# A stencil stage, two transformer layers and a gated response head

A Trainium2 kernel in raw Bass, and a series of changes to it. Each change is traced through the code, then its result is given.

The kernel runs one program on each engine in a single block, and every order between engines is a counted semaphore. Pool and DVE form stencil products, from which DVE writes `X`; then for each of two layers `project` walks four groups of four batches. In it, or for the first groups just before it, DVE normalizes into `xn`, PE transposes into `P`, ACT evacuates into `xT`, PE projects, and ACT and DVE split the queries and keys into three bf16 parts that SP stores and gathers back into `QS` and `KS`. Slot 0 or 1 of `xn`, `xT` and the PSUM banks is picked by `g % 2`, so group 2 reuses what group 0 used. Attention and the feed-forward part follow, and a response head closes the kernel.

## The inputs

The reference program's inputs, by name, type and shape:

~~~text
x: float32 [16, 128, 128]
condB_dt: float32 [16]
itok_B_34_63: int32 [16]
fside_Bx16xSxS_0: float32 [16, 16, 128, 128]
condB_gatescore: float32 [16]
condB_safetyscore: float32 [16]
mask_Bx1xSxS_bk0: bool [16, 1, 128, 128]
L0_cond_A_grid: float32 [2, 128, 128]
L0_cond_B_grid: float32 [3, 128, 128]
L1_cond_W_ada: float32 [128, 256]
L1_cond_b_ada: float32 [256]
L1_cond_Wq: float32 [128, 128]
L1_cond_bq: float32 [128]
L1_cond_Wk: float32 [128, 128]
L1_cond_bk: float32 [128]
L1_cond_Wv: float32 [128, 128]
L1_cond_bv: float32 [128]
L1_cond_Wo: float32 [128, 128]
L1_cond_bo: float32 [128]
L1_cond_W1: float32 [128, 512]
L1_cond_b1: float32 [512]
L1_cond_W2: float32 [512, 128]
L1_cond_b2: float32 [128]
L1_cond_g2: float32 [128]
L1_cond_beta2: float32 [128]
L2_cond_Wq: float32 [128, 128]
L2_cond_bq: float32 [128]
L2_cond_Wk: float32 [128, 128]
L2_cond_bk: float32 [128]
L2_cond_Wv: float32 [128, 128]
L2_cond_bv: float32 [128]
L2_cond_Wo: float32 [128, 128]
L2_cond_bo: float32 [128]
L2_cond_W1: float32 [128, 512]
L2_cond_b1: float32 [512]
L2_cond_W2: float32 [512, 128]
L2_cond_b2: float32 [128]
L2_cond_gamma1: float32 [128]
L2_cond_beta1: float32 [128]
L2_cond_gamma2: float32 [128]
L2_cond_beta2: float32 [128]
L3_cond_U: float32 [128, 32]
L3_cond_V: float32 [128, 32]
L3_cond_safety_bias: float32 [128]
L3_cond_gate_w1: float32 [32, 128]
L3_cond_gate_b1: float32 [32]
L3_cond_gate_w2: float32 [1, 32]
L3_cond_gate_b2: float32 [1]
L3_cond_resp_w: float32 [128, 32]
L3_cond_resp_b: float32 [128]
~~~

## The kernel

This version passes the check below. Parts that the changes do not touch are left out, as marked.

~~~python
from contextlib import ExitStack
import numpy as np
import concourse.bass as bass
from concourse import mybir
F32 = mybir.dt.float32
BF16 = mybir.dt.bfloat16
I32 = mybir.dt.int32
U32 = mybir.dt.uint32
U8 = mybir.dt.uint8
ALU = mybir.AluOpType
ACT = mybir.ActivationFunctionType
AX = mybir.AxisListType
ds = bass.ds
B, S, D, H, DH, FF = 16, 128, 128, 16, 8, 512
GB = 4
NG = B // GB
GW = GB * D
PR = H // 2
HU = H // 2
UW = HU * S
NU = 2 * B
R = 32
NF = FF // 128
SLOTS = 8
HROWS = SLOTS * DH
TOK = B * S
LN_EPS = 1e-5
GS_EPS = 1e-8
NEG = -1e30
ISQ = float(DH) ** -0.5
MAGIC = 0x5F3759DF
C_ID, C_PD1, C_ND1, C_HD2, C_CAUS, C_FREQ, C_PHASE, C_QUART, C_GSM = 0, 128, 256, 384, 512, 640, 641, 642, 643
C_ALL = C_GSM + 2 * R
V_BADA, V_G2, V_BETA2, V_B1, V_GA1, V_BE1, V_GA2, V_BE2, V_B1B = 0, 2, 3, 4, 8, 9, 10, 11, 12
V_ALL = 16
# ... lines 36 to 59 left out
def build(nc, a, out):
    ctx = ExitStack()
    with ctx:
        def sb(name, shape, dt=F32):
            return ctx.enter_context(nc.sbuf_tensor(name, shape, dt))
        def sem(name):
            return ctx.enter_context(nc.semaphore(name))
        X = sb("X", [128, B, D])
        V = sb("V", [128, B, D])
        CTX = sb("CTX", [128, B, D])
        QS = sb("QS", [128, PR, TOK], BF16)
        KS = sb("KS", [128, PR, 2, TOK], BF16)
        FS = sb("FS", [128, 4, HU, S])
        VP = sb("VP", [128, 2, H, 32])
        MSK = sb("MSK", [128, B, S], BF16)
        CST = sb("CST", [128, C_ALL])
        IDB = sb("IDB", [128, 128], BF16)
        CAUS = sb("CAUS", [128, 128], BF16)
        WQK = sb("WQK", [128, 2, 2, D])
        WV = sb("WV", [128, 2, D])
        WO = sb("WO", [128, 2, D])
        W1 = sb("W1", [128, 2, FF])
        W2 = sb("W2", [128, 2, NF, D])
        VR = sb("VR", [32, 128])
        VRP = sb("VRP", [4, 128])
        VRT = sb("VRT", [4, 128])
        COL = sb("COL", [128, V_ALL])
        BQK = sb("BQK", [128, 4])
        BVB = sb("BVB", [128, 2, D])
        BOB = sb("BOB", [128, 2, D])
        B2B = sb("B2B", [128, 2, D])
        CB = sb("CB", [128, 2, D])
        DTB = sb("DTB", [128, B])
        GATE = sb("GATE", [128, B])
        SAFE = sb("SAFE", [128, B])
        MOD = sb("MOD", [128, B])
        GB2 = sb("GB2", [128, 1])
        ADA = sb("ADA", [128, 2, B])
        MV = sb("MV", [128, B, 2])
        ST6 = sb("ST6", [128, B, 6])
        RS = sb("RS", [128, B])
        NMR = sb("NMR", [128, B])
        NT = sb("NT", [128, B])
        NI = sb("NI", [128, B], I32)
        NY = sb("NY", [128, B])
        MX = sb("MX", [128, 4, HU])
        RSUM = sb("RSUM", [128, H])
        RM = sb("RM", [128, D])
# ... lines 108 to 110 left out
        DUM = sb("DUM", [128, 8])
        SM = sb("SM", [128, 64])
        WORK = sb("WORK", [128, 8320])
        P = ctx.enter_context(nc.psum_tensor("P", [128, 8, 512], F32))
        QKD = nc.dram_tensor("qk_parts", (2, 2, 3, 128, TOK), BF16, kind="Internal").ap()
# ... lines 116 to 130 left out
        def early(at, *shape, buf=V[:, :, :].rearrange("p b d -> p (b d)")):
            v = buf[:, at:at + int(np.prod(shape))]
            if len(shape) == 1:
                return v
            names = " ".join(f"d{i}" for i in range(len(shape)))
            return v.rearrange(f"p ({names}) -> p {names}", **{f"d{i}": n for i, n in enumerate(shape)})
        EMB = early(0, 8, B)
        TI = early(128, B).bitcast(I32)
        WADA = early(144, 2 * D)
        LW = early(400, D)
        WQ0 = early(528, 2, 2, D)
        MU8 = early(1040, B * S // 4).bitcast(U8).rearrange("q (b k) -> q b k", b=B)
        GRID = sb("GRID", [128, 5, D])
        GRT = sb("GRT", [128, 3, D])
# ... lines 145 to 148 left out
        LR = sb("LR", [128, R])
        late = FS[:, :, :, :].rearrange("p a h k -> p (a h k)")
        UT = early(0, 2, D, buf=late)
        BST = early(256, D, buf=late)
# ... lines 153 to 155 left out
        RWT = sb("RWT", [R, D])
        AF = work(0, 2, GW)
# ... lines 158 to 165 left out
        SE = work(0, 4, HU, S)
# ... lines 167 to 173 left out
        pl = work(8192, 2, 16)
        ld_const, ld_vec, ld_w, ld_gs, ld_mask, ld_row = (sem(f"ld_{n}") for n in ("const", "vec", "w", "gs", "mask", "row"))
        f_landed = [sem(f"f_landed{g}") for g in range(NG)]
        fs_landed = [sem(f"fs_landed{k}") for k in range(5)]
        gs_dot, gs_norm, gs_step, gs_chain = sem("gs_dot"), sem("gs_norm"), sem("gs_step"), sem("gs_chain")
        su_pe, su_dve, su_act = sem("setup_pe"), sem("setup_dve"), sem("setup_act")
        zeros_set, mask_set, vrp_turned = sem("zeros_set"), sem("mask_set"), sem("biases_turned")
        s_prod, s_fT, s_fTp, s_H, s_U, s_df, s_stage, s_x0 = (sem(n) for n in (
            "stencil_products", "f_transposed", "fT_products", "H_ready", "U_ready", "df_ready", "stage_ready", "x_ready"))
        stats_st, stats_done, newton = sem("stats_st"), sem("stats_done"), sem("newton")
        p_norm, p_T, p_xT, p_back, p_nat, p_q, p_qf, p_r, p_q2, p_q3, p_v = (sem(n) for n in (
            "normed", "transposed", "xT_ready", "x_back", "x_natural", "qkv_ready", "qk_evacuated", "qk_rest", "qk_second",
            "qk_third", "v_ready"))
        parts_out = [sem("parts_out0"), sem("parts_out1")]
# ... lines 188 to 200 left out
        GS = R // 2
        N_CONST = 5 * 16
        N_VEC = 16 * 16
        N_STACK = 12 * 16
        N_GS = 3 * 16
        N_W = 14 * 16
        N_ROW = 10 * 16
        block = ctx.enter_context(nc.Block())
        @block.sync
        def _(sp):
            sp.dma_start(CST[:, :], a["consts"]).then_inc(ld_const, 16)
            sp.dma_start(GRID[:, 0:2, :], a["L0_cond_A_grid"].rearrange("c x y -> x c y")).then_inc(ld_const, 16)
            sp.dma_start(GRID[:, 2:5, :], a["L0_cond_B_grid"].rearrange("c x y -> x c y")).then_inc(ld_const, 16)
            sp.dma_start(DTB[:, :], a["condB_dt"][None, :].to_broadcast([128, B])).then_inc(ld_const, 16)
            sp.dma_start(TI, a["itok_B_34_63"][None, :].to_broadcast([128, B])).then_inc(ld_const, 16)
            for g in range(NG):
                sp.dma_start(fS[:, g, :].rearrange("p (b y) -> p b y", b=GB),
                             a["x"][GB * g:GB * g + GB].rearrange("b x y -> x b y")).then_inc(f_landed[g], 16)
            sp.dma_start(MU8.bitcast(I32), a["mask_Bx1xSxS_bk0"].rearrange("b o q k -> q b (o k)")).then_inc(ld_mask, 16)
            vecs = [("L1_cond_b_ada", V_BADA, 2), ("L1_cond_g2", V_G2, 1), ("L1_cond_beta2", V_BETA2, 1), ("L1_cond_b1", V_B1, 4),
                    ("L2_cond_gamma1", V_GA1, 1), ("L2_cond_beta1", V_BE1, 1), ("L2_cond_gamma2", V_GA2, 1),
                    ("L2_cond_beta2", V_BE2, 1), ("L2_cond_b1", V_B1B, 4)]
            for name, at, n in vecs:
                sp.dma_start(VR[at:at + n, :], a[name].rearrange("(n d) -> n d", n=n)).then_inc(ld_vec, 16)
            sp.dma_start(GB1[:, :], a["L3_cond_gate_b1"][:, None], allow_slow_non_contiguous=True).then_inc(ld_vec, 16)
# ... lines 226 to 239 left out
            for l in range(2):
                n = f"L{l + 1}_cond_"
                sp.dma_start(BVB[:, l, :], a[n + "bv"][None, :].to_broadcast([128, D])).then_inc(ld_row, 16)
                sp.dma_start(BOB[:, l, :], a[n + "bo"][None, :].to_broadcast([128, D])).then_inc(ld_row, 16)
                sp.dma_start(B2B[:, l, :], a[n + "b2"][None, :].to_broadcast([128, D])).then_inc(ld_row, 16)
            sp.dma_start(CB[:, 0, :], a["L3_cond_resp_b"][None, :].to_broadcast([128, D])).then_inc(ld_row, 16)
            sp.dma_start(CB[:, 1, :], a["L3_cond_safety_bias"][None, :].to_broadcast([128, D])).then_inc(ld_row, 16)
            sp.dma_start(GATE[:, :], a["condB_gatescore"][None, :].to_broadcast([128, B])).then_inc(ld_row, 16)
            sp.dma_start(SAFE[:, :], a["condB_safetyscore"][None, :].to_broadcast([128, B])).then_inc(ld_row, 16)
            for u in range(6):
                for rows in (slice(0, 64), slice(64, 128)):
                    dst = FS[rows, u, :, :] if u < 4 else FS2[rows, u - 4, :, :]
                    sp.dma_start(dst, a["fside_Bx16xSxS_0"][u // 2, HU * (u % 2):HU * (u % 2) + HU, rows, :].rearrange("h q k -> q h k"))\
                      .then_inc(fs_landed[min(u, 4)], 16)
            sp.dma_start(gsb[:, 0, 0, :], a["L3_cond_U"]).then_inc(ld_gs, 16)
            sp.dma_start(gsb[:, 0, 1, :], a["L3_cond_V"]).then_inc(ld_gs, 16)
            sp.dma_start(LR[:, :], a["L3_cond_resp_w"]).then_inc(ld_gs, 16)
            def stacks(l):
                def parts(g):
                    sp.wait_ge(p_q3, 2 * (NG * l + g + 1))
                    for m in range(2):
                        sp.dma_start(QKD[l, m, :, :, g * GW:(g + 1) * GW].rearrange("s r t -> r s t"), qp[:, g % 2, m, :, :])\
                          .then_inc(parts_out[g % 2], 16)
                def gather(g, some=range(6)):
                    cols = slice(g * GW, (g + 1) * GW)
                    if g == 0:
                        if l == 0:
                            sp.wait_ge(zeros_set, 4)
                        else:
                            sp.wait_ge(a_qk, NU)
                    sp.wait_ge(parts_out[g % 2], 32 * ((NG // 2) * l + g // 2 + 1))
                    if (l or g) and 0 in some:
                        sp.wait_ge(stacks_in, N_STACK * (NG * l + g))
                    for k in some:
                        h2, part = k // 3, k % 3
                        s0, n = ((0, 3), (3, 3), (6, 2))[part]
                        rows = slice(64 * h2 + DH * s0, 64 * h2 + DH * (s0 + n))
                        sp.dma_start(QS[rows, :, cols],
                                     QKD[l, 0, part:part + 1, 64 * h2:64 * h2 + 64, cols].rearrange("s (d r) t -> s d r t", r=PR)
                                     .to_broadcast([n, DH, PR, GW])).then_inc(stacks_in, 16)
                        sp.dma_start(KS[rows, :, h2, cols],
                                     QKD[l, 1, 0:n, 64 * h2:64 * h2 + 64, cols].rearrange("s (d r) t -> s d r t", r=PR)).then_inc(stacks_in, 16)
                parts(0)
                parts(1)
# ... lines 284 to 297 left out
            def bias_in(i, c):
                sp.wait_ge(a_add, 4 * i + c - 3)
                for rows in (slice(0, 64), slice(64, 128)):
                    src = a["fside_Bx16xSxS_0"][ds(2 * i + c // 2, 1), HU * (c % 2):HU * (c % 2) + HU, rows, :]
                    sp.dma_start(FS[rows, c, :, :], src.rearrange("b h q k -> q (b h) k")).then_inc(fs_landed[c], 16)
# ... lines 303 to 311 left out
        def _(pool):
            def products():
                for g in range(NG):
                    par = g % 2
                    f4 = fS[:, g, :].rearrange("p (b y) -> p b y", b=GB)
                    pool.wait_ge(f_landed[g], 16)
                    if g >= 2:
                        pool.wait_ge(s_df, g - 1)
                    for dst, m in ((AF, 0), (BFv, 2)):
                        pool.tensor_tensor(dst[:, par, :].rearrange("p (b y) -> p b y", b=GB), f4,
                                           GRID[:, m:m + 1, :].to_broadcast([128, GB, D]), ALU.mult).then_inc(s_prod, 1)
            pool.wait_ge(ld_const, N_CONST)
            products()
            vp5 = VP[:, :, :, :].rearrange("k p (r h2) (w e) -> k (p r) h2 w e", h2=2, w=2)
            pool.memset(VP[:, :, :, :], 0.0).then_inc(zeros_set, 1)
            pool.wait_ge(zeros_set, 1)
            for h2 in range(2):
                pool.memset(vp5[:, :, h2, h2, DH:DH + 1], 1.0).then_inc(mask_set, 1)
                pool.wait_ge(mask_set, h2 + 1)
            pool.tensor_scalar(CAUS[:, :], CST[:, C_CAUS:C_CAUS + 128], 1.0, 0.0, ALU.mult, ALU.add).then_inc(zeros_set, 1)
            pool.wait_ge(zeros_set, 2)
            pool.wait_ge(ld_mask, 16)
            pool.tensor_scalar(MSK[:, :, :], MU8, NEG, 0.0, ALU.mult, ALU.add).then_inc(mask_set, 1)
            pool.wait_ge(mask_set, 3)
            pool.memset(KS[0:64, :, 1, :].bitcast(U32), 0).then_inc(zeros_set, 1)
            pool.wait_ge(zeros_set, 3)
            pool.memset(KS[64:128, :, 0, :].bitcast(U32), 0).then_inc(zeros_set, 1)
            def pad_v(l, b, par):
                u = NU * l
                pool.wait_ge(a_pv, u + 2 * b - 2)
                src = V[:, ds(b, 1), :].rearrange("k o (r e) -> k (o r) e", r=PR)
                for h2 in range(2):
                    pool.tensor_copy(vp5[:, PR * par:PR * par + PR, h2, h2, 0:DH], src[:, :, DH * h2:DH * h2 + DH]).then_inc(a_vp, 1)
            def pad_first(l, b):
                src = V[:, b, :].rearrange("k (r e) -> k r e", r=PR)
                for h2 in range(2):
                    pool.tensor_copy(vp5[:, PR * b:PR * b + PR, h2, h2, 0:DH], src[:, :, DH * h2:DH * h2 + DH]).then_inc(a_vp, 1)
            def shift(u, c):
                pool.wait_ge(a_max, u + 1)
                pool.tensor_tensor(SE[:, c, :, :], SE[:, c, :, :],
                                   MX[:, c, :, None].to_broadcast([128, HU, S]), ALU.subtract).then_inc(a_sub, 1)
            pool.wait_ge(zeros_set, 4)
            pool.wait_ge(p_v, NG)
            pad_first(0, 0)
            pad_first(0, 1)
            def gs_turn(k, par):
                s, d = gsb[:, par, :, :], gsb[:, 1 - par, :, :]
                pool.wait_ge(gs_mask, k + 1)
                pool.tensor_tensor(gpr[:, :, :], gcm[:, :, 1:R], s[:, :, 0:1].to_broadcast([128, 2, R - 1]), ALU.mult).then_inc(gs_pool, 1)
                pool.wait_ge(gs_inv, 2 * k + 1)
                pool.tensor_tensor(d[:, :, R - 1], s[:, :, 0], gws[:, 6:8], ALU.mult).then_inc(gs_pool, 1)
                pool.wait_ge(gs_inv, 2 * k + 2)
                pool.wait_ge(gs_pool, 3 * k + 1)
                pool.tensor_tensor(gpr[:, :, :], gpr[:, :, :], gws[:, 8:10, None].to_broadcast([128, 2, R - 1]), ALU.mult).then_inc(gs_pool, 1)
                pool.wait_ge(gs_pool, 3 * k + 3)
                pool.tensor_tensor(d[:, :, 0:R - 1], s[:, :, 1:R], gpr[:, :, :], ALU.subtract).then_inc(gs_step, 1)
            def slot(i, c):
                if c % 2 == 0 and (not isinstance(i, int) or 2 <= 2 * i + (c - 2) // 2 < B):
                    pad_v(0, 2 * i + (c - 2) // 2, ((c - 2) // 2) % 2)
                if c % 2 == 0 and (not isinstance(i, int) or 0 < 4 * i + c <= NU):
                    gs_turn(2 * i + c // 2 - 1, (c // 2 + 1) % 2)
                if not isinstance(i, int) or 4 * i + c < NU:
                    shift(4 * i + c, c)
# ... lines 375 to 384 left out
            def slot1(i, c):
                b = 2 * i + (c - 2) // 2
                if c % 2 == 0 and (not isinstance(i, int) or 0 < 4 * i + c <= NU):
                    gs_turn(GS + 2 * i + c // 2 - 1, (c // 2 + 1) % 2)
                if c % 2 == 0 and (not isinstance(i, int) or 2 <= b < B):
                    pad_v(1, b, ((c - 2) // 2) % 2)
# ... lines 391 to 397 left out
        def _(pe):
            mm, tr = nc.tensor.matmul, nc.tensor.transpose
            pe.wait_ge(ld_const, N_CONST)
            for m in range(3):
                ins = tr(P[:, 5, 128 * m:128 * m + 128], GRID[:, (1, 3, 4)[m], :], ident)
# ... lines 403 to 411 left out
            def vectors():
                pe.wait_ge(ld_vec, N_VEC)
                tr(P[:, 7, 0:R], LW[0:R, :], ident[0:R, 0:R])
                tr(P[:, 7, 64:64 + V_ALL], VR[0:V_ALL, :], ident[0:V_ALL, 0:V_ALL])
                pe.wait_ge(vrp_turned, 1)
                tr(P[:, 7, 128:132], VRT[0:4, :], ident[0:4, 0:4]).then_inc(su_pe, 1)
                pe.wait_ge(su_dve, 2)
                for m in range(2):
                    ins = mm(P[:, 6, B * m:B * m + B], WADA[:, 128 * m:128 * m + 128], EMB[:, 7, :], start=True, stop=True)
                ins.then_inc(su_pe, 1)
# ... lines 422 to 443 left out
            def project(l):
                pe.wait_ge(ld_w, N_W)
                def turn(g):
                    n, par = NG * l + g + 1, g % 2
                    pe.wait_ge(p_norm, n)
                    if g >= 2:
                        pe.wait_ge(p_xT, n - 2)
                        if l == 0:
                            pe.wait_ge(p_nat, g - 1)
                    for j in range(GB):
                        ins = tr(P[:, par, D * j:D * j + D], xn[:, par, j, :], ident)
                    ins.then_inc(p_T, 1)
                if l == 0:
                    pe.wait_ge(s_fTp, 3 * NG)
                    pe.wait_ge(s_U, NG)
                else:
                    pe.wait_ge(m_g, NF * NG)
                turn(0)
                for g in range(NG):
                    n, par = NG * l + g + 1, g % 2
                    if g + 1 < NG:
                        turn(g + 1)
                    if g == 1:
                        pe.wait_ge(*((m_t, NG) if l else (s_stage, NG)))
                    elif g == 0 and l:
                        pe.wait_ge(m_t, NG - 1)
                    elif g == 0:
                        pe.wait_ge(su_act, 8)
                    pe.wait_ge(p_xT, n)
                    if l == 0:
                        for j in range(GB):
                            ins = tr(P[:, par, D * j:D * j + D], xT[:, par, D * j:D * j + D], ident)
                        ins.then_inc(p_back, 1)
                    if g >= 2:
                        pe.wait_ge(p_qf, 4 * (n - 2))
                        pe.wait_ge(p_v, n - 2)
                    for m in range(2):
                        mm(P[:, 2 + 2 * par + m, :], WQK[:, l, m, :], xT[:, par, :], start=True, stop=True).then_inc(p_q, 1)
                    for j in range(GB):
                        ins = mm(P[:, 6 + par, D * j:D * j + D], xT[:, par, D * j:D * j + D], WV[:, l, :], start=True, stop=True)
                    ins.then_inc(p_q, 1)
            def attention(l):
                base = NU * l
                def scores(u, i, c):
                    if l or not isinstance(u, int) or u >= 2:
                        pe.wait_ge(a_add, u - 1)
                    b = 2 * i + c // 2
                    if c == 0:
                        pe.wait_ge(stacks_in, N_STACK * (NG * l + 1 + i // 2))
                    for k in range(2):
                        bank = P[:, 2 * (c % 2) + k, :]
                        mask = CAUS[:, None, :] if l else MSK[:, ds(b, 1), :]
                        mm(bank, IDB[:, :], mask.to_broadcast([128, 4, S]), start=True, stop=False, skip_group_check=True)
                        for r in range(2):
                            pr = 4 * (c % 2) + 2 * k + r
                            ins = mm(bank[:, 256 * r:256 * r + 256], QS[:, pr, ds(b * S, S)], KS[:, pr, :, ds(b * S, S)],
                                     start=False, stop=(r == 1), skip_group_check=True)
                    ins.then_inc(a_qk, 1)
                def gs_dots(k, i, c):
                    if isinstance(k, int) and k == 0:
                        pe.wait_ge(ld_gs, N_GS)
                    else:
# ... lines 506 to 513 left out
                def transposes(u, c):
                    pe.wait_ge(a_exp, u + 1)
                    if l or not isinstance(u, int) or u:
                        pe.wait_ge(a_pT, u)
                    for hh in range(HU):
                        ins = tr(P[:, 4 + hh // 4, S * (hh % 4):S * (hh % 4) + S], SE[:, c, hh, :], ident)
                    ins.then_inc(a_T, 1)
# ... lines 521 to 543 left out
                    def live(lag):
                        return not isinstance(i, int) or 0 <= 4 * i + c - lag < NU
# ... lines 546 to 575 left out
            def turn_context(l, g):
                pe.wait_ge(a_ctx, B * l + GB * (g + 1))
                if g >= 2:
                    pe.wait_ge(o_cT, NG * l + g - 1)
                for j in range(GB):
                    ins = tr(P[:, g % 2, D * j:D * j + D], CTX[:, GB * g + j, :], ident)
                ins.then_inc(o_T, 1)
# ... lines 583 to 590 left out
            def feed_forward(l):
                def turn(g):
                    n = NG * l + g + 1
                    pe.wait_ge(m_n, n)
                    if g >= 2:
                        pe.wait_ge(m_hT, n - 2)
                    for j in range(GB):
                        ins = tr(P[:, g % 2, D * j:D * j + D], cS[:, g % 2, j, :], ident)
                    ins.then_inc(m_T, 1)
# ... lines 600 to 656 left out
            for l in range(2):
                project(l)
                if l == 0:
                    pe.wait_ge(mask_set, 3)
                    pe.wait_ge(zeros_set, 4)
                pe.wait_ge(p_v, NG * (l + 1))
                pe.wait_ge(p_qf, 4 * NG * (l + 1))
                attention(l)
                feed_forward(l)
            def turn(g):
                pe.wait_ge(m_x, NG + g + 1)
                if g == 1:
                    pe.wait_ge(rm_dve, 5)
                if g >= 2:
                    pe.wait_ge(r_hT, g - 1)
                for j in range(GB):
                    ins = tr(P[:, g % 2, D * j:D * j + D], X[:, GB * g + j, :], ident)
                ins.then_inc(r_T, 1)
            def gate(g):
                pe.wait_ge(r_h1, g + 1)
                mm(P[:, 6 + g % 2, 0:GB], W2G[:, :].to_broadcast([R, 128]), pl[0:R, g % 2, 4:4 + GB], start=True, stop=True).then_inc(r_g2, 1)
# ... lines 678 to 696 left out
        def _(act):
            af = nc.scalar.activation
            act.wait_ge(ld_const, N_CONST)
            af(IDB[:, :], ident, ACT.Copy).then_inc(su_act, 1)
            act.wait_ge(su_dve, 1)
# ... lines 702 to 704 left out
            act.wait_ge(ld_vec, N_VEC)
            af(VRT[:, :].rearrange("n (h d r) -> n h d r", h=2, d=DH),
               VRP[:, :].rearrange("n (r h d) -> n h d r", h=2, d=DH), ACT.Copy).then_inc(vrp_turned, 1)
            act.wait_ge(ld_w, N_W)
            for l in range(2):
                for m in range(2):
                    af(WQK[:, l, m, :].rearrange("k (h d r) -> k h d r", h=2, d=DH),
                       WQ0[:, l, m, :].rearrange("k (r h d) -> k h d r", h=2, d=DH), ACT.Copy).then_inc(su_act, 1)
            act.wait_ge(su_pe, 3)
            act.wait_ge(su_dve, 3)
# ... lines 715 to 717 left out
            def project(l):
                def evac(g):
                    n, par = NG * l + g + 1, g % 2
                    act.wait_ge(p_T, n)
                    if g >= 2:
                        act.wait_ge(p_q, 3 * (n - 2))
                    if l == 0:
                        for j in range(GB):
                            b = GB * g + j
                            ins = af(xT[:, par, D * j:D * j + D], P[:, par, D * j:D * j + D], ACT.Identity,
                                     bias=ADA[:, 1, b:b + 1], scale=ADA[:, 0, b:b + 1])
                    else:
                        ins = af(xT[:, par, :], P[:, par, :], ACT.Identity, bias=COL[:, V_BE1:V_BE1 + 1],
                                 scale=COL[:, V_GA1:V_GA1 + 1])
                    ins.then_inc(p_xT, 1)
                evac(0)
                for g in range(NG):
                    n, par = NG * l + g + 1, g % 2
                    if g + 1 < NG:
                        evac(g + 1)
                    if n == 1:
                        act.wait_ge(s_stage, NG)
                    for m in range(2):
                        act.wait_ge(p_q, 3 * (n - 1) + m + 1)
                        if m == 0 and g >= 2:
                            act.wait_ge(p_q3, 2 * (n - 2))
                            act.wait_ge(parts_out[par], 32 * (2 * l + g // 2))
                        for dst in (qf[:, par, m, :], qp[:, par, m, 0, :]):
                            af(dst, P[:, 2 + 2 * par + m, :], ACT.Identity, bias=BQK[:, 2 * l + m:2 * l + m + 1],
                               scale=ISQ if m == 0 else 1.0).then_inc(p_qf, 1)
                    for m in range(2):
                        act.wait_ge(p_r, 2 * (n - 1) + m + 1)
                        af(qp[:, par, m, 1, :], qr[:, m, :], ACT.Copy).then_inc(p_q2, 1)
            def attention(l):
                base = NU * l
                def gs_norm_of(u):
                    act.wait_ge(gs_mask, u + 1)
                    af(gws[:, 2:4], gcm[:, :, 0], ACT.Ln).then_inc(gs_log, 1)
                    act.wait_ge(gs_log, u + 1)
                    af(gws[:, 0:2], gws[:, 2:4], ACT.Exp, scale=0.5).then_inc(gs_norm, 1)
                def exps(u, c):
                    act.wait_ge(a_add if l else a_sub, u + 1)
                    af(SE[:, c, :, :], SE[:, c, :, :], ACT.Exp).then_inc(a_exp, 1)
                def evac(u, c):
                    act.wait_ge(a_T, u + 1)
                    if isinstance(u, int) and u == base:
                        act.wait_ge(parts_out[0], 32 * (NG // 2) * (l + 1))
                    if l or not isinstance(u, int) or u >= 2:
                        act.wait_ge(a_pv, u - 1)
                    af(pT[:, c % 2, :, :].rearrange("p h k -> p (h k)"), P[:, 4:6, :].rearrange("p a k -> p (a k)"), ACT.Copy).then_inc(a_pT, 1)
                def context(b, par):
                    act.wait_ge(a_pv, base + 2 * b + 2)
                    af(cs[:, par, :], P[:, 6, 0:2 * S], ACT.Copy).then_inc(a_cs, 1)
                def slot(i, c):
                    def live(lag):
                        return not isinstance(i, int) or 0 <= 4 * i + c - lag < NU
                    u = base + 4 * i + c
                    if c % 2 == 0 and live(1):
                        gs_norm_of(GS * l + 2 * i + c // 2 - 1)
                    if live(3):
                        evac(u - 3, (c - 3) % 4)
                    if live(1):
                        exps(u - 1, (c - 1) % 4)
                    if c % 2 and live(5):
                        context(2 * i + (c - 5) // 2, ((c - 5) // 2) % 2)
                act.preload_act_table_set("natural_log_exp_and_others")
                for k in range(8):
                    slot(k // 4, k % 4)
                with act.Fori(2, B // 2) as i:
                    for c in range(4):
                        slot(i, c)
                for k in range(NU, NU + 6):
                    slot(k // 4, k % 4)
                    if k < NU + 3:
                        out_projection(l, k - NU)
                out_projection(l, NG - 1)
            def out_projection(l, g):
                act.wait_ge(o_T, NG * l + g + 1)
                if g >= 2:
                    act.wait_ge(o_wo, NG * l + g - 1)
                af(cT[:, g % 2, :], P[:, g % 2, :], ACT.Copy).then_inc(o_cT, 1)
            def feed_forward(l):
                sc, bi, b1 = ((V_G2, V_BETA2, V_B1), (V_GA2, V_BE2, V_B1B))[l]
                def evac(g):
                    n = NG * l + g + 1
                    act.wait_ge(m_T, n)
                    if g >= 2:
                        act.wait_ge(m_f, NF * (n - 2))
                    af(cT[:, g % 2, :], P[:, g % 2, :], ACT.Identity, bias=COL[:, bi:bi + 1], scale=COL[:, sc:sc + 1]).then_inc(m_hT, 1)
# ... lines 807 to 822 left out
            af(MOD[:, :], SAFE[:, :], ACT.Sigmoid).then_inc(su_act, 1)
            def evac(g):
                act.wait_ge(r_T, g + 1)
                if g >= 2:
                    act.wait_ge(r_m, g - 1)
                    act.wait_ge(r_pl, g - 1)
                af(cT[:, g % 2, :], P[:, g % 2, :], ACT.Copy).then_inc(r_hT, 1)
# ... lines 830 to 843 left out
        def _(dve):
            v = nc.vector
            chain = [0]
            def link(ins):
                chain[0] += 1
                ins.then_inc(su_chain, 1)
                dve.wait_ge(su_chain, chain[0])
            dve.wait_ge(ld_const, N_CONST)
            link(v.tensor_copy(EMB[:, 0, :], TI))
            link(v.tensor_scalar(EMB[:, 1, :], EMB[:, 0, :], 40.0, None, ALU.mult))
# ... lines 854 to 867 left out
            def four(t):
                return t.rearrange("p (b y) -> p b y", b=GB)
            def stats(src, b):
                v.bn_stats(ST6[:, b, :], src[:, b, :]).then_inc(stats_done, 1)
            newton_at = [0]
            def rstd(k, half):
                def nl(ins):
                    newton_at[0] += 1
                    ins.then_inc(newton, 1)
                    dve.wait_ge(newton, newton_at[0])
                h = slice(half * B // 2, (half + 1) * B // 2)
                dve.wait_ge(stats_done, B * (k - 1) + (half + 1) * B // 2)
                me, mo, se, so = ST6[:, h, 1], ST6[:, h, 4], ST6[:, h, 2], ST6[:, h, 5]
                mean2, dev, r, x, g0, y = MV[:, h, 0], MV[:, h, 1], RS[:, h], NT[:, h], NI[:, h], NY[:, h]
                nl(v.tensor_tensor(dev, me, mo, ALU.subtract))
                nl(v.tensor_tensor(r, se, so, ALU.add))
                nl(v.scalar_tensor_tensor(dev, dev, 0.25, dev, ALU.mult, ALU.mult))
                nl(v.tensor_scalar(r, r, 1.0 / D, LN_EPS, ALU.mult, ALU.add))
                nl(v.tensor_tensor(x, r, dev, ALU.add))
                nl(v.tensor_scalar(g0, x.bitcast(I32), 1, None, ALU.arith_shift_right))
                nl(v.tensor_scalar(y.bitcast(I32), g0, -1.0, float(MAGIC), ALU.mult, ALU.add))
                nl(v.tensor_tensor(mean2, me, mo, ALU.add))
                for _ in range(3):
                    nl(v.tensor_tensor(r, y, y, ALU.mult))
                    nl(v.scalar_tensor_tensor(r, r, -0.5, x, ALU.mult, ALU.mult))
                    nl(v.scalar_tensor_tensor(y, r, 1.5, y, ALU.add, ALU.mult))
                nl(v.scalar_tensor_tensor(NMR[:, h], mean2, -0.5, y, ALU.mult, ALU.mult))
            def normed(dst, src, g, done):
                for j in range(GB):
                    b = GB * g + j
                    ins = v.tensor_scalar(dst[:, g % 2, j, :], src[:, b, :], NY[:, b:b + 1], NMR[:, b:b + 1], ALU.mult, ALU.add)
                ins.then_inc(done, 1)
            def vectors():
                dve.wait_ge(su_pe, 2)
                v.tensor_copy(W1T[:, :], P[:, 7, 0:R])
                v.tensor_copy(COL[:, :], P[:, 7, 64:64 + V_ALL]).then_inc(su_chain, 1)
                chain[0] += 1
                for m in range(2):
                    v.tensor_scalar(BQK[:, m:4:2], P[:, 7, 128 + m:132:2], 1.0 if m else ISQ, None, ALU.mult)
                dve.wait_ge(su_chain, chain[0])
                v.tensor_scalar(COL[:, V_BADA:V_BADA + 1], COL[:, V_BADA:V_BADA + 1], 1.0, None, ALU.add).then_inc(su_dve, 1)
            def stencil_products(g):
                par = g % 2
                dve.wait_ge(s_fT, g + 1)
                if g >= 2:
                    dve.wait_ge(s_df, g - 1)
                for m in (2, 0, 1):
                    v.tensor_tensor(four(fT[:, par, m, :]), four(P[:, par, :]), GRT[:, m:m + 1, :].to_broadcast([128, GB, D]), ALU.mult).then_inc(s_fTp, 1)
            def subtract_flux(g):
                par = g % 2
                dve.wait_ge(s_H, g + 1)
                dve.wait_ge(s_prod, 2 * g + 2)
                v.tensor_tensor(AF[:, par, :], AF[:, par, :], P[:, 2 + par, :], ALU.subtract).then_inc(s_U, 1)
            stencil_products(0)
            stencil_products(1)
            subtract_flux(0)
            for g in range(NG):
                par = g % 2
                if g == NG - 1:
                    vectors()
                    rstd(1, 0)
                    dve.wait_ge(s_df, NG - 1)
                    normed(xn, X, 0, p_norm)
                dve.wait_ge(s_df, g + 1)
                for j in range(GB):
                    b = GB * g + j
                    ins = v.scalar_tensor_tensor(X[:, b, :], P[:, 4 + par, D * j:D * j + D],
                                                 DTB[:, b:b + 1], fS[:, g, D * j:D * j + D], ALU.mult, ALU.add)
                ins.then_inc(s_stage, 1)
                if g + 1 < NG:
                    subtract_flux(g + 1)
                dve.wait_ge(s_stage, g + 1)
                v.tensor_scalar(X[:, GB * g:GB * g + GB, :], X[:, GB * g:GB * g + GB, :], 0.0, None, ALU.max).then_inc(s_x0, 1)
                dve.wait_ge(s_x0, g + 1)
                if g + 2 < NG:
                    stencil_products(g + 2)
                for j in range(GB):
                    stats(X, GB * g + j)
            def project(l):
                def later_groups():
                    rstd(2 * l + 1, 1)
                    for g in range(2, NG):
                        dve.wait_ge(p_T, NG * l + g - 1)
                        normed(xn, X, g, p_norm)
                if l == 0:
                    normed(xn, X, 1, p_norm)
                    later_groups()
                elif -1 < 0:
                    later_groups()
                if l == 0:
                    dve.wait_ge(ld_row, N_ROW)
                    dve.wait_ge(mask_set, 3)
                    dve.wait_ge(su_act, 8)
                for g in range(NG):
                    par, n = g % 2, NG * l + g + 1
                    grp = slice(GB * g, GB * g + GB)
                    if l == 0:
                        dve.wait_ge(p_back, n)
                        v.tensor_tensor(X[:, grp, :], four(P[:, par, :]), BOB[:, 0:1, :].to_broadcast([128, GB, D]), ALU.add).then_inc(p_nat, 1)
                    for m in range(2):
                        dve.wait_ge(p_qf, 4 * (n - 1) + 2 * m + 2)
                        if n > 1:
                            dve.wait_ge(p_q3, 2 * (n - 2) + m + 1)
                        v.tensor_tensor(qr[:, m, :], qf[:, par, m, :], qp[:, par, m, 0, :], ALU.subtract).then_inc(p_r, 1)
                    dve.wait_ge(p_q, 3 * n)
                    v.tensor_tensor(V[:, grp, :], four(P[:, 6 + par, :]), BVB[:, l:l + 1, :].to_broadcast([128, GB, D]), ALU.add).then_inc(p_v, 1)
                    for m in range(2):
                        dve.wait_ge(p_q2, 2 * (n - 1) + m + 1)
                        v.tensor_tensor(qp[:, par, m, 2, :], qr[:, m, :], qp[:, par, m, 1, :], ALU.subtract).then_inc(p_q3, 1)
                    if l and g == -1:
                        later_groups()
            def attention(l):
                base = NU * l
                def gs_copy(k, i, c):
                    dve.wait_ge(gs_dot, k + 1)
                    v.tensor_tensor(gcm[:, :, :], P[:, 7, 256:256 + 2 * R].rearrange("p (m c) -> p m c", m=2),
                                    CST[:, None, ds(C_GSM + k, R)].to_broadcast([128, 2, R]), ALU.mult).then_inc(gs_mask, 1)
                def gs_scale(k, step):
                    if step == 0:
                        dve.wait_ge(gs_norm, k + 1)
                        v.tensor_scalar(gws[:, 4:6], gws[:, 0:2], GS_EPS, None, ALU.add).then_inc(gs_chain, 1)
                    elif step == 1:
                        dve.wait_ge(gs_chain, k + 1)
                        v.reciprocal(gws[:, 6:8], gws[:, 4:6]).then_inc(gs_inv, 1)
                    else:
                        dve.wait_ge(gs_inv, 2 * k + 1)
                        v.tensor_tensor(gws[:, 8:10], gws[:, 6:8], gws[:, 6:8], ALU.mult).then_inc(gs_inv, 1)
                def slot(i, c):
                    def live(lag):
                        return not isinstance(i, int) or 0 <= 4 * i + c - lag < NU
# ... lines 998 to 1000 left out
                    if live(0):
# ... lines 1002 to 1004 left out
                        if l == 0:
                            if isinstance(i, int) and 4 * i + c in (4, 5):
                                dve.wait_ge(fs_landed[4], 64)
                                bias = FS2[:, c, :, :]
                            else:
                                dve.wait_ge(fs_landed[c], 32 * (i + 1 if c >= 2 or isinstance(i, int) and i == 0 else i))
                                bias = FS[:, c, :, :]
                            v.tensor_tensor(SE[:, c, :, :], ps, bias, ALU.add).then_inc(a_add, 1)
# ... lines 1013 to 1034 left out
                def row_sums(b):
                    dve.wait_ge(a_ct, B * l + b + 1)
                    v.reciprocal(RSUM[:, :], ct[:, :, DH]).then_inc(a_rs, 1)
                def context(b):
                    dve.wait_ge(a_rs, B * l + b + 1)
                    dst = CTX[:, b, :] if isinstance(b, int) else CTX[:, ds(b, 1), :].rearrange("p o d -> p (o d)")
                    v.tensor_tensor(dst.rearrange("p (h d) -> p h d", h=H), ct[:, :, 0:DH],
                                    RSUM[:, :, None].to_broadcast([128, H, DH]), ALU.mult).then_inc(a_ctx, 1)
                for k in range(8):
                    slot(k // 4, k % 4)
# ... lines 1045 to 1056 left out
                slot(NU // 4 + 1, 0)
                dve.wait_ge(p_norm, NG * (l + 1))
                rstd(2 * l + 2, 0)
                normed(cS, x1, 0, m_n)
# ... lines 1061 to 1111 left out
            def response_matrix(k):
                dve.wait_ge(rm_pe, k + 1)
                if k == 0:
                    v.tensor_copy(RWT[:, :], P[0:R, 0, 256:384])
                dst, ps = ((UT[0:R, :, :], P[0:R, 0, 0:256].rearrange("p (m d) -> p m d", m=2)), (BST, P[:, 1, 0:128]),
                           (BBm, P[:, 1, 128:128 + R]), (BBTt[:, :], P[0:R, 1, 256:384]), (RM[:, :], P[:, 1, 384:512]))[k]
                v.tensor_copy(dst, ps).then_inc(rm_dve, 1)
# ... lines 1119 to 1125 left out
            for g in range(NG):
# ... lines 1127 to 1133 left out
                dve.wait_ge(r_ba, n)
                v.tensor_tensor(pl[:, par, 12:12 + GB], pl[:, par, 8:8 + GB], MOD[:, GB * g:GB * g + GB], ALU.mult).then_inc(r_st, 1)
                dve.wait_ge(r_t, n)
                dve.wait_ge(r_st, n)
# ... lines 1138 to 1142 left out
_INS = ['x', 'condB_dt', 'itok_B_34_63', 'fside_Bx16xSxS_0', 'condB_gatescore', 'condB_safetyscore', 'mask_Bx1xSxS_bk0',
# ... lines 1144 to 1147 left out
def kernel(**inputs):
# ... lines 1149 to 1157 left out
    for name, arr in host.items():
        arrays[f"in_{name}"] = arr
        args[name] = nc.dram_tensor(f"in_{name}", arr.shape, _mybir.dt.from_np(arr.dtype), kind="ExternalInput").ap()
    out = nc.dram_tensor("out_0", (B, S, D), F32, kind="ExternalOutput").ap()
# ... lines 1162 to 1165 left out
~~~

## The check

Each version is built for the chip and then run in the instruction-level simulator with its race detector on. The run must end, and the outputs must be finite and agree with the reference within bounds. A version can fail by a data race (a PSUM bank conflict among them), a semaphore race, a deadlock, NaN or inf, wrong values, a read of memory that it has not written, or a refusal by the build. The simulator fills memory that was never written with NaN and refuses most reads of bytes that still belong to an earlier tile.

## Change 1, to the kernel above

~~~diff
--- before.py
+++ after.py
@@ -350,7 +350,6 @@
                 pool.wait_ge(a_max, u + 1)
                 pool.tensor_tensor(SE[:, c, :, :], SE[:, c, :, :],
                                    MX[:, c, :, None].to_broadcast([128, HU, S]), ALU.subtract).then_inc(a_sub, 1)
-            pool.wait_ge(zeros_set, 4)
             pool.wait_ge(p_v, NG)
             pad_first(0, 0)
             pad_first(0, 1)
@@ -461,7 +460,7 @@
                 turn(0)
                 for g in range(NG):
                     n, par = NG * l + g + 1, g % 2
-                    if g + 1 < NG:
+                    if g + 1 < NG and g != 1:
                         turn(g + 1)
                     if g == 1:
                         pe.wait_ge(*((m_t, NG) if l else (s_stage, NG)))
@@ -482,6 +481,8 @@
                     for j in range(GB):
                         ins = mm(P[:, 6 + par, D * j:D * j + D], xT[:, par, D * j:D * j + D], WV[:, l, :], start=True, stop=True)
                     ins.then_inc(p_q, 1)
+                    if g == 1:
+                        turn(2)
             def attention(l):
                 base = NU * l
                 def scores(u, i, c):
@@ -733,7 +734,7 @@
                 evac(0)
                 for g in range(NG):
                     n, par = NG * l + g + 1, g % 2
-                    if g + 1 < NG:
+                    if g + 1 < NG and g != 1:
                         evac(g + 1)
                     if n == 1:
                         act.wait_ge(s_stage, NG)
@@ -748,6 +749,8 @@
                     for m in range(2):
                         act.wait_ge(p_r, 2 * (n - 1) + m + 1)
                         af(qp[:, par, m, 1, :], qr[:, m, :], ACT.Copy).then_inc(p_q2, 1)
+                    if g == 1:
+                        evac(2)
             def attention(l):
                 base = NU * l
                 def gs_norm_of(u):
@@ -944,16 +947,8 @@
                 for j in range(GB):
                     stats(X, GB * g + j)
             def project(l):
-                def later_groups():
-                    rstd(2 * l + 1, 1)
-                    for g in range(2, NG):
-                        dve.wait_ge(p_T, NG * l + g - 1)
-                        normed(xn, X, g, p_norm)
                 if l == 0:
                     normed(xn, X, 1, p_norm)
-                    later_groups()
-                elif -1 < 0:
-                    later_groups()
                 if l == 0:
                     dve.wait_ge(ld_row, N_ROW)
                     dve.wait_ge(mask_set, 3)
@@ -974,8 +969,11 @@
                     for m in range(2):
                         dve.wait_ge(p_q2, 2 * (n - 1) + m + 1)
                         v.tensor_tensor(qp[:, par, m, 2, :], qr[:, m, :], qp[:, par, m, 1, :], ALU.subtract).then_inc(p_q3, 1)
-                    if l and g == -1:
-                        later_groups()
+                    if g == 0:
+                        rstd(2 * l + 1, 1)
+                        for later in range(2, NG):
+                            dve.wait_ge(p_T, NG * l + later - 1)
+                            normed(xn, X, later, p_norm)
             def attention(l):
                 base = NU * l
                 def gs_copy(k, i, c):
~~~

The change drops Pool's `zeros_set` wait before `pad_first`, moves PE's `turn(2)` and ACT's `evac(2)` to the end of group 1, and moves DVE's later `rstd` and `normed` calls behind group 0. Two things are to be checked: whether `pad_first` writes `VP` only after the memsets of `VP` have finished, and whether the waits on `p_norm`, `p_T`, `p_xT` and `p_q3` form no cycle.

`pool.memset(VP[:, :, :, :], 0.0)` raises `zeros_set` to 1 and the two ones memsets raise `mask_set` to 1 and 2. Pool waits for each count at once, so `VP` is complete before `pad_first`. PE's `turn(2)` needs `p_norm` 3, `p_xT` 1 and `p_nat` 1. DVE's group 0 and the `normed` calls behind it need `p_back` 1, `p_qf` 4, `p_q` 3, `p_q2` 2 and `p_T` 2, all produced before `turn(2)` and `evac(2)`, and ACT's `project` asks for `p_q3` only from group 2 on. No cycle closes.

What decides is `pool.memset(KS[64:128, :, 0, :].bitcast(U32), 0)`. It raises `zeros_set` to 4, and Pool has waited only for 3. `p_v` comes from DVE, whose `project` asks Pool for `mask_set` 3 alone. The cores share out an instruction's partitions in sixteens: core 0 writes 64 to 79 in this memset, core 4 in the 128-partition `tensor_copy`. The Trainium skill's page "GPSIMD Engine Reference" states that consecutive Pool instructions are no barrier between cores. Two cores can write those partitions at once, a data race although the bytes differ.

Verdict: it fails with a data race.

Result: the version failed with a data race.

~~~text
RaceCondition: Serialization hazard (Pool instruction with Q7 core 0 writing SBUF partitions 64-79 then Pool instruction with Q7 core 4 writing SBUF partitions 64-79): the earlier instruction is Pool instruction #20 and engine Pool is only synchronized with Pool instructions through #19 when the current instruction issues; two Q7 cores both reading, or both writing, the same 16 SBUF partitions at the same time can corrupt data and hang the Pool engine (seen on trn2 hardware). Make the Pool engine wait for the earlier instruction's completion before it issues the current one.
Earlier instruction:
I-381 :  PL Memset wait:S[zeros_set]>=3 out=[dt.uint32@KS_set+1048576:[[16384, 64], [2048, 8], [1, 1024]]] mode=Const constant=0  update:S[zeros_set]++1
Current instruction:
[cut]
~~~

## Change 2, to the kernel above

~~~diff
--- before.py
+++ after.py
@@ -918,11 +918,6 @@
                 dve.wait_ge(s_H, g + 1)
                 dve.wait_ge(s_prod, 2 * g + 2)
                 v.tensor_tensor(AF[:, par, :], AF[:, par, :], P[:, 2 + par, :], ALU.subtract).then_inc(s_U, 1)
-            stencil_products(0)
-            stencil_products(1)
-            subtract_flux(0)
-            for g in range(NG):
-                par = g % 2
                 if g == NG - 1:
                     vectors()
                     rstd(1, 0)
@@ -934,8 +929,6 @@
                     ins = v.scalar_tensor_tensor(X[:, b, :], P[:, 4 + par, D * j:D * j + D],
                                                  DTB[:, b:b + 1], fS[:, g, D * j:D * j + D], ALU.mult, ALU.add)
                 ins.then_inc(s_stage, 1)
-                if g + 1 < NG:
-                    subtract_flux(g + 1)
                 dve.wait_ge(s_stage, g + 1)
                 v.tensor_scalar(X[:, GB * g:GB * g + GB, :], X[:, GB * g:GB * g + GB, :], 0.0, None, ALU.max).then_inc(s_x0, 1)
                 dve.wait_ge(s_x0, g + 1)
~~~

The change deletes the opening stencil calls, the header of the DVE group loop and the call of `subtract_flux` for the next group, leaving the loop's body indented under `subtract_flux`. Two things are to be checked: whether `s_fTp` and `s_U` reach the `3 * NG` and `NG` that PE's `project` waits for, and whether every group of `X` is written before `normed` reads it.

`stencil_products` adds 3 to `s_fTp` per call and `subtract_flux` adds 1 to `s_U`. The diff removes both callers of `subtract_flux` and the two opening calls of `stencil_products`. The one call left, `stencil_products(g + 2)`, now stands inside the body of `subtract_flux`, which nobody calls. Both semaphores stay at 0, while PE's `project` waits for 12 and for 4, so PE can never pass.

The lines that first fill `X`, `v.scalar_tensor_tensor(X[:, b, :], ...` and the one with `ALU.max`, lie in the same uncalled body, together with `rstd(1, 0)`. DVE's `project(0)` opens with `normed(xn, X, 1, p_norm)`. That function holds no wait; it reads `X[:, b, :]` for `b` from 4 to 7, with `NY` and `NMR` columns that `rstd` has not filled either. The write beside `p_nat` comes later in `project`.

No printed wait of DVE before this read is on PE, and a deadlock exists only once no engine can go on. The read of unwritten `X` is therefore met before the deadlock.

Verdict: it reads memory that it has not written, or goes out of bounds.

Result: the version read memory that it had not written, or went out of bounds.

~~~text
RuntimeError: Attempt to read data for sbuf tensor X (id: 6) accessed memory that's uninitialized
~~~

## Change 3, to the kernel above

~~~diff
--- before.py
+++ after.py
@@ -204,7 +204,7 @@
         N_STACK = 12 * 16
         N_GS = 3 * 16
         N_W = 14 * 16
-        N_ROW = 10 * 16
+        N_ROW = 11 * 16
         block = ctx.enter_context(nc.Block())
         @block.sync
         def _(sp):
@@ -216,7 +216,6 @@
             for g in range(NG):
                 sp.dma_start(fS[:, g, :].rearrange("p (b y) -> p b y", b=GB),
                              a["x"][GB * g:GB * g + GB].rearrange("b x y -> x b y")).then_inc(f_landed[g], 16)
-            sp.dma_start(MU8.bitcast(I32), a["mask_Bx1xSxS_bk0"].rearrange("b o q k -> q b (o k)")).then_inc(ld_mask, 16)
             vecs = [("L1_cond_b_ada", V_BADA, 2), ("L1_cond_g2", V_G2, 1), ("L1_cond_beta2", V_BETA2, 1), ("L1_cond_b1", V_B1, 4),
                     ("L2_cond_gamma1", V_GA1, 1), ("L2_cond_beta1", V_BE1, 1), ("L2_cond_gamma2", V_GA2, 1),
                     ("L2_cond_beta2", V_BE2, 1), ("L2_cond_b1", V_B1B, 4)]
@@ -246,6 +245,7 @@
             sp.dma_start(CB[:, 1, :], a["L3_cond_safety_bias"][None, :].to_broadcast([128, D])).then_inc(ld_row, 16)
             sp.dma_start(GATE[:, :], a["condB_gatescore"][None, :].to_broadcast([128, B])).then_inc(ld_row, 16)
             sp.dma_start(SAFE[:, :], a["condB_safetyscore"][None, :].to_broadcast([128, B])).then_inc(ld_row, 16)
+            sp.dma_start(MU8.bitcast(I32), a["mask_Bx1xSxS_bk0"].rearrange("b o q k -> q b (o k)")).then_inc(ld_row, 16)
             for u in range(6):
                 for rows in (slice(0, 64), slice(64, 128)):
                     dst = FS[rows, u, :, :] if u < 4 else FS2[rows, u - 4, :, :]
@@ -327,14 +327,10 @@
             pool.wait_ge(zeros_set, 1)
             for h2 in range(2):
                 pool.memset(vp5[:, :, h2, h2, DH:DH + 1], 1.0).then_inc(mask_set, 1)
-                pool.wait_ge(mask_set, h2 + 1)
             pool.tensor_scalar(CAUS[:, :], CST[:, C_CAUS:C_CAUS + 128], 1.0, 0.0, ALU.mult, ALU.add).then_inc(zeros_set, 1)
-            pool.wait_ge(zeros_set, 2)
-            pool.wait_ge(ld_mask, 16)
+            pool.wait_ge(ld_row, N_ROW)
             pool.tensor_scalar(MSK[:, :, :], MU8, NEG, 0.0, ALU.mult, ALU.add).then_inc(mask_set, 1)
-            pool.wait_ge(mask_set, 3)
             pool.memset(KS[0:64, :, 1, :].bitcast(U32), 0).then_inc(zeros_set, 1)
-            pool.wait_ge(zeros_set, 3)
             pool.memset(KS[64:128, :, 0, :].bitcast(U32), 0).then_inc(zeros_set, 1)
             def pad_v(l, b, par):
                 u = NU * l
@@ -350,7 +346,23 @@
                 pool.wait_ge(a_max, u + 1)
                 pool.tensor_tensor(SE[:, c, :, :], SE[:, c, :, :],
                                    MX[:, c, :, None].to_broadcast([128, HU, S]), ALU.subtract).then_inc(a_sub, 1)
+            pool.wait_ge(ld_const, N_CONST)
+            products()
+            pool.memset(VP[:, :, :, :], 0.0).then_inc(zeros_set, 1)
+            pool.wait_ge(zeros_set, 1)
+            pool.memset(KS[0:64, :, 1, :].bitcast(U32), 0).then_inc(zeros_set, 1)
+            pool.wait_ge(zeros_set, 2)
+            pool.memset(KS[64:128, :, 0, :].bitcast(U32), 0).then_inc(zeros_set, 1)
+            pool.wait_ge(zeros_set, 3)
+            vp5 = VP[:, :, :, :].rearrange("k p (r h2) (w e) -> k (p r) h2 w e", h2=2, w=2)
+            for h2 in range(2):
+                pool.memset(vp5[:, :, h2, h2, DH:DH + 1], 1.0).then_inc(mask_set, 1)
+                pool.wait_ge(mask_set, h2 + 1)
+            pool.tensor_scalar(CAUS[:, :], CST[:, C_CAUS:C_CAUS + 128], 1.0, 0.0, ALU.mult, ALU.add).then_inc(zeros_set, 1)
             pool.wait_ge(zeros_set, 4)
+            pool.wait_ge(ld_row, N_ROW)
+            pool.tensor_scalar(MSK[:, :, :], MU8,
+                               NEG, 0.0, ALU.mult, ALU.add).then_inc(mask_set, 1)
             pool.wait_ge(p_v, NG)
             pad_first(0, 0)
             pad_first(0, 1)
@@ -748,6 +760,8 @@
                     for m in range(2):
                         act.wait_ge(p_r, 2 * (n - 1) + m + 1)
                         af(qp[:, par, m, 1, :], qr[:, m, :], ACT.Copy).then_inc(p_q2, 1)
+                    if g == 1:
+                        evac(2)
             def attention(l):
                 base = NU * l
                 def gs_norm_of(u):
@@ -939,21 +953,14 @@
                 dve.wait_ge(s_stage, g + 1)
                 v.tensor_scalar(X[:, GB * g:GB * g + GB, :], X[:, GB * g:GB * g + GB, :], 0.0, None, ALU.max).then_inc(s_x0, 1)
                 dve.wait_ge(s_x0, g + 1)
-                if g + 2 < NG:
-                    stencil_products(g + 2)
                 for j in range(GB):
                     stats(X, GB * g + j)
             def project(l):
-                def later_groups():
-                    rstd(2 * l + 1, 1)
-                    for g in range(2, NG):
-                        dve.wait_ge(p_T, NG * l + g - 1)
-                        normed(xn, X, g, p_norm)
-                if l == 0:
-                    normed(xn, X, 1, p_norm)
-                    later_groups()
-                elif -1 < 0:
-                    later_groups()
+                normed(xn, X, 1, p_norm)
+                rstd(2 * l + 1, 1)
+                for g in range(2, NG):
+                    dve.wait_ge(p_T, NG * l + g - 1)
+                    normed(xn, X, g, p_norm)
                 if l == 0:
                     dve.wait_ge(ld_row, N_ROW)
                     dve.wait_ge(mask_set, 3)
@@ -974,8 +981,11 @@
                     for m in range(2):
                         dve.wait_ge(p_q2, 2 * (n - 1) + m + 1)
                         v.tensor_tensor(qp[:, par, m, 2, :], qr[:, m, :], qp[:, par, m, 1, :], ALU.subtract).then_inc(p_q3, 1)
-                    if l and g == -1:
-                        later_groups()
+                    if g == 0:
+                        rstd(2 * l + 1, 1)
+                        for later in range(2, NG):
+                            dve.wait_ge(p_T, NG * l + later - 1)
+                            normed(xn, X, later, p_norm)
             def attention(l):
                 base = NU * l
                 def gs_copy(k, i, c):
~~~

The change moves the mask load onto `ld_row`, removes several Pool waits, adds a second Pool setup sequence and an `evac(2)`, drops `stencil_products(g + 2)`, and places later-group normalization both before and inside DVE's project loop. Two things are to be checked: whether `s_fTp` reaches the `3 * NG` that PE awaits, and whether `zeros_set` and `mask_set` reach each awaited count only after the writes it stands for.

DVE still calls `stencil_products(0)` and `stencil_products(1)`, three increments each through `for m in (2, 0, 1)`; the call for `g + 2` is gone. `s_fTp` stops at 6, and `pe.wait_ge(s_fTp, 3 * NG)` asks for 12, so PE will stall.

In Pool's first setup sequence `pool.wait_ge(zeros_set, 1)` is the only wait left on Pool's own work, and it covers the `VP` memset. `pool.wait_ge(ld_row, N_ROW)` speaks of loads alone. The `MSK` instruction spans 128 partitions, which the cores share in sixteens, so core 4 writes 64 to 79. The memset of `KS[0:64, ...]` uses cores 0 to 3 on partitions they already held. The memset of `KS[64:128, ...]` begins at partition 64, so core 0 writes 64 to 79 once its own shares are done, while core 4 may still be writing `MSK` there. That is a data race.

Pool gets here in spite of the stall: `products()` waits for `s_df` up to 2, groups 0 and 1, whose products are issued. The deadlock would need Pool to have stopped as well.

Verdict: it fails with a data race.

Result: the version failed with a data race.

~~~text
RaceCondition: Serialization hazard (Pool instruction with Q7 core 4 writing SBUF partitions 64-79 then Pool instruction with Q7 core 0 writing SBUF partitions 64-79): the earlier instruction is Pool instruction #18 and engine Pool is only synchronized with Pool instructions through #14 when the current instruction issues; two Q7 cores both reading, or both writing, the same 16 SBUF partitions at the same time can corrupt data and hang the Pool engine (seen on trn2 hardware). Make the Pool engine wait for the earlier instruction's completion before it issues the current one.
Earlier instruction:
[cut]
~~~

## Change 4, to the kernel above

~~~diff
--- before.py
+++ after.py
@@ -246,6 +246,7 @@
             sp.dma_start(CB[:, 1, :], a["L3_cond_safety_bias"][None, :].to_broadcast([128, D])).then_inc(ld_row, 16)
             sp.dma_start(GATE[:, :], a["condB_gatescore"][None, :].to_broadcast([128, B])).then_inc(ld_row, 16)
             sp.dma_start(SAFE[:, :], a["condB_safetyscore"][None, :].to_broadcast([128, B])).then_inc(ld_row, 16)
+            sp.dma_start(MU8.bitcast(I32), a["mask_Bx1xSxS_bk0"].rearrange("b o q k -> q b (o k)")).then_inc(ld_row, 16)
             for u in range(6):
                 for rows in (slice(0, 64), slice(64, 128)):
                     dst = FS[rows, u, :, :] if u < 4 else FS2[rows, u - 4, :, :]
@@ -264,7 +265,7 @@
                     cols = slice(g * GW, (g + 1) * GW)
                     if g == 0:
                         if l == 0:
-                            sp.wait_ge(zeros_set, 4)
+                            sp.wait_ge(zeros_set, 3)
                         else:
                             sp.wait_ge(a_qk, NU)
                     sp.wait_ge(parts_out[g % 2], 32 * ((NG // 2) * l + g // 2 + 1))
@@ -350,7 +351,6 @@
                 pool.wait_ge(a_max, u + 1)
                 pool.tensor_tensor(SE[:, c, :, :], SE[:, c, :, :],
                                    MX[:, c, :, None].to_broadcast([128, HU, S]), ALU.subtract).then_inc(a_sub, 1)
-            pool.wait_ge(zeros_set, 4)
             pool.wait_ge(p_v, NG)
             pad_first(0, 0)
             pad_first(0, 1)
@@ -461,7 +461,7 @@
                 turn(0)
                 for g in range(NG):
                     n, par = NG * l + g + 1, g % 2
-                    if g + 1 < NG:
+                    if g + 1 < NG and g != 1:
                         turn(g + 1)
                     if g == 1:
                         pe.wait_ge(*((m_t, NG) if l else (s_stage, NG)))
@@ -748,6 +748,8 @@
                     for m in range(2):
                         act.wait_ge(p_r, 2 * (n - 1) + m + 1)
                         af(qp[:, par, m, 1, :], qr[:, m, :], ACT.Copy).then_inc(p_q2, 1)
+                    if g == 1:
+                        evac(2)
             def attention(l):
                 base = NU * l
                 def gs_norm_of(u):
@@ -944,16 +946,11 @@
                 for j in range(GB):
                     stats(X, GB * g + j)
             def project(l):
-                def later_groups():
-                    rstd(2 * l + 1, 1)
-                    for g in range(2, NG):
-                        dve.wait_ge(p_T, NG * l + g - 1)
-                        normed(xn, X, g, p_norm)
-                if l == 0:
-                    normed(xn, X, 1, p_norm)
-                    later_groups()
-                elif -1 < 0:
-                    later_groups()
+                normed(xn, X, 1, p_norm)
+                rstd(2 * l + 1, 1)
+                for g in range(2, NG):
+                    dve.wait_ge(p_T, NG * l + g - 1)
+                    normed(xn, X, g, p_norm)
                 if l == 0:
                     dve.wait_ge(ld_row, N_ROW)
                     dve.wait_ge(mask_set, 3)
@@ -974,8 +971,6 @@
                     for m in range(2):
                         dve.wait_ge(p_q2, 2 * (n - 1) + m + 1)
                         v.tensor_tensor(qp[:, par, m, 2, :], qr[:, m, :], qp[:, par, m, 1, :], ALU.subtract).then_inc(p_q3, 1)
-                    if l and g == -1:
-                        later_groups()
             def attention(l):
                 base = NU * l
                 def gs_copy(k, i, c):
~~~

The change adds a `MU8` load on `ld_row`, lowers the gather's `zeros_set` wait to 3, drops Pool's wait, skips `turn(g + 1)` at group 1, adds an `evac(2)`, and runs DVE's normalization up front in both layers. Two things are to be checked: whether `p_T` reaches every count that ACT and DVE await, and whether every write of `MU8` lands before `V` is written over it.

PE calls `turn(0)`, `turn(1)` and, at `g` 2, `turn(3)`; the test `g != 1` removes `turn(2)`, and nothing else calls it. `p_T` gains 3 in layer 0. DVE's waits for 1 and 2 are met, but ACT's `evac(3)` waits for 4, so ACT would stop there for good.

SP issues the `MU8` load twice, first for `ld_mask` and again behind `SAFE` for `ld_row`, without awaiting `ld_mask` in between. Both write the same bytes of `V`. The Trainium skill's page "DMA: Bandwidth & Descriptors" says a later transfer on a queue may finish its write before an earlier one, so the two writes are unordered: a data race.

The two carry equal data, so their order does not change the bytes. The count matters too: eleven loads now add 176, `N_ROW` stays 160, and DVE's wait no longer shows that the load landed before `V[:, grp, :]` is written. SP issues it ahead of `stacks`, whereas ACT's stall comes at group 2, so the race is met first.

Verdict: it fails with a data race.

Result: the version failed with a data race.

~~~text
RaceCondition: Single-core race (core 0)
WRITE(V) without proper synchronization with prior op WRITE(V) that updates ld_mask to 16, but this WRITE only waited on ld_mask >= 0. Both are SDMA packets (numbered per (queue, engine) ring, over the whole run, in the order their producers registered them): prior is packets on HWDGE queue of SP (qSPDynamicHW) engines 0,1,2,3,4,5,6,7,8,9,10,11,12,13,14,15 (#9 on engine 0); current is packets on HWDGE queue of SP (qSPDynamicHW) engines 0,1,2,3,4,5,6,7,8,9,10,11,12,13,14,15 (#50 on engine 0): same ring (engine 0), but no packet from #9 up to (not including) #50 carries DMB or WB, and a bit on t [cut]
[cut]
~~~

## Change 5, to the kernel above

~~~diff
--- before.py
+++ after.py
@@ -944,16 +944,8 @@
                 for j in range(GB):
                     stats(X, GB * g + j)
             def project(l):
-                def later_groups():
-                    rstd(2 * l + 1, 1)
-                    for g in range(2, NG):
-                        dve.wait_ge(p_T, NG * l + g - 1)
-                        normed(xn, X, g, p_norm)
                 if l == 0:
                     normed(xn, X, 1, p_norm)
-                    later_groups()
-                elif -1 < 0:
-                    later_groups()
                 if l == 0:
                     dve.wait_ge(ld_row, N_ROW)
                     dve.wait_ge(mask_set, 3)
@@ -974,8 +966,11 @@
                     for m in range(2):
                         dve.wait_ge(p_q2, 2 * (n - 1) + m + 1)
                         v.tensor_tensor(qp[:, par, m, 2, :], qr[:, m, :], qp[:, par, m, 1, :], ALU.subtract).then_inc(p_q3, 1)
-                    if l and g == -1:
-                        later_groups()
+                    if g == 0:
+                        rstd(2 * l + 1, 1)
+                        for later in range(2, NG):
+                            dve.wait_ge(p_T, NG * l + later - 1)
+                            normed(xn, X, later, p_norm)
             def attention(l):
                 base = NU * l
                 def gs_copy(k, i, c):
~~~

The change moves DVE's second-half `rstd` and the `normed` calls for groups 2 and 3 from the start of `project` to the end of its group 0, in both layers. Two things are to be checked: whether DVE can finish group 0 without anything that PE or ACT does only after `p_norm` counts group 2, and whether `X` for groups 2 and 3 is still unmodified when `normed` reads it.

PE reaches `turn(2)` at the top of `g` 1, after `turn(0)`, `turn(1)` and all of group 0, which gives `p_T` 2, `p_back` 1 and `p_q` 3. ACT reaches `evac(2)` at the same point, after `evac(1)`, four `p_qf` and two `p_q2`. DVE's group 0 waits for `p_back` 1, `p_qf` 2 and 4, `p_q` 3, and `p_q2` 1 and 2. None of these lies behind `p_norm` 3. The moved loop then waits for `p_T` 1 and 2, already due from `turn(0)` and `turn(1)`, and lifts `p_norm` to 4. Layer 1 repeats this with `p_T` 5 and 6 and `p_norm` 8.

In `project` DVE writes `X[:, grp, :]` only under `if l == 0`, and at `g` 0 `grp` is batches 0 to 3. Batches 8 to 15 are written at `g` 2 and 3, behind `p_back` 3 and 4. PE produces those counts after `turn(2)` and `turn(3)`, which wait for `p_norm` 3 and 4. The moved `normed` calls therefore read the same `X`, and layer 1's `project` writes none.

Verdict: it passes the check.

Result: the version passed the check.

## Change 6, on top of change 5

~~~diff
--- before.py
+++ after.py
@@ -461,7 +461,7 @@
                 turn(0)
                 for g in range(NG):
                     n, par = NG * l + g + 1, g % 2
-                    if g + 1 < NG:
+                    if g + 1 < NG and g != 1:
                         turn(g + 1)
                     if g == 1:
                         pe.wait_ge(*((m_t, NG) if l else (s_stage, NG)))
@@ -482,6 +482,8 @@
                     for j in range(GB):
                         ins = mm(P[:, 6 + par, D * j:D * j + D], xT[:, par, D * j:D * j + D], WV[:, l, :], start=True, stop=True)
                     ins.then_inc(p_q, 1)
+                    if g == 1:
+                        turn(2)
             def attention(l):
                 base = NU * l
                 def scores(u, i, c):
@@ -733,7 +735,7 @@
                 evac(0)
                 for g in range(NG):
                     n, par = NG * l + g + 1, g % 2
-                    if g + 1 < NG:
+                    if g + 1 < NG and g != 1:
                         evac(g + 1)
                     if n == 1:
                         act.wait_ge(s_stage, NG)
@@ -748,6 +750,8 @@
                     for m in range(2):
                         act.wait_ge(p_r, 2 * (n - 1) + m + 1)
                         af(qp[:, par, m, 1, :], qr[:, m, :], ACT.Copy).then_inc(p_q2, 1)
+                    if g == 1:
+                        evac(2)
             def attention(l):
                 base = NU * l
                 def gs_norm_of(u):
~~~

The change moves PE's `turn(2)` behind group 1's projections and ACT's `evac(2)` to the end of ACT's group 1, in both layers. Two things are to be checked: whether the waits on `p_norm`, `p_T`, `p_xT`, `p_q2` and `p_q3` across PE, ACT and DVE form no cycle, and whether group 0's readers of `P[:, 0, :]` and `xT[:, 0, :]` finish before group 2 overwrites them.

DVE's group 0 waits for `p_back` 1, `p_qf` 4, `p_q` 3 and `p_q2` 2, all from group 0 of PE and ACT. It then waits for `p_T` 1 and 2, from `turn(0)` and `turn(1)`, and lifts `p_norm` to 4. PE projects group 1 on `p_xT` 2 from `evac(1)`. ACT's `p_q2` copies there need `p_r` 4, for which DVE needs `p_back` 2, `p_qf` 8 and its own `p_q3` 2. `turn(2)` needs `p_norm` 3, `p_xT` 1 and `p_nat` 1; `evac(2)` needs `p_T` 3 and `p_q` 3. Each count comes from an earlier step, so no cycle closes.

`P[:, 0, :]` is read by `evac(0)`, which raises `p_xT` to 1, and in layer 0 by the add that raises `p_nat` to 1. `turn(2)` awaits both; layer 1 has no back transposes, and `p_xT` 5 suffices. `xT[:, 0, :]` is read by group 0's transposes and matmuls, which complete in program order. The last `WV` matmul makes `p_q` 3, or 15 in layer 1, exactly the `3 * (n - 2)` that `evac(2)` awaits.

Verdict: it passes the check.

Result: the version passed the check.
